# A change to a kernel

A Trainium2 kernel in raw Bass. Each change is traced through the code before it is run; then its result is given, and at the end why.

## The inputs

From the reference program:

~~~python
kernel_name = 'mk_conv_preact_d4_conv_nchw64_r2_9d4c15'
~~~

The reference program's inputs, by name, type and shape:

~~~text
x: float32 [2, 32, 64, 64]
L0_conv_conv_w: float32 [32, 32, 3, 3]
L0_conv_off_w: float32 [18, 32, 3, 3]
L0_conv_off_b: float32 [18]
L0_conv_mask_w: float32 [9, 32, 3, 3]
L0_conv_mask_b: float32 [9]
L0_conv_gamma: float32 [32]
L0_conv_beta: float32 [32]
L1_conv_weight: float32 [32, 32, 1, 1]
L1_conv_alpha_x: float32 []
L1_conv_alpha_w: float32 []
L2_conv_offset_w: float32 [18, 32, 3, 3]
L2_conv_offset_b: float32 [18]
L2_conv_deform_w: float32 [32, 32, 3, 3]
L2_conv_deform_b: float32 [32]
L3_conv_w1: float32 [32, 32]
L3_conv_b1: float32 [32]
L3_conv_w2: float32 [32, 32]
L3_conv_b2: float32 [32]
L3_conv_w3: float32 [32, 32]
L3_conv_b3: float32 [32]
~~~

## The kernel

This version passes the check below. Parts that the changes do not touch are left out, as marked.

~~~python
import concourse.bass as bass
from concourse import mybir
from contextlib import ExitStack
F32 = mybir.dt.float32
BF16 = mybir.dt.bfloat16
I32 = mybir.dt.int32
U32 = mybir.dt.uint32
ALU = mybir.AluOpType
ACT = mybir.ActivationFunctionType
AXIS_X = mybir.AxisListType.X
B, C, H, W = 2, 32, 64, 64
N = H * W
TAPS = 9
P = 128
TILES = N // P
# ... lines 16 to 19 left out
BLK = 512
NBLK = N // BLK
# ... lines 22 to 24 left out
IMG_ROWS = H + 4
CHUNK = 2 * P
TAP3 = 3 * P
OFFS = 3 * TAPS
# ... lines 29 to 37 left out
DENSE = 3
GATHERED = (TILES - 4 * DENSE, TILES)
FIRST_OF = (0, GATHERED[0])
# ... lines 41 to 51 left out
SCORES, SUMS, FREE, SAMPLES = 0, 4, 5, 7
def build(nc, x, off_w, off_b, conv_w, gamma, beta, l1_w, l1_ax, l1_aw, off2_w, off2_b, conv2_w, conv2_b,
          w123, b123, out):
    ctx = ExitStack()
    with ctx:
        def sb(name, shape, dt=F32):
            return ctx.enter_context(nc.sbuf_tensor(name, shape, dt))
        def sem(name):
            return ctx.enter_context(nc.semaphore(name))
        quad_table = [[nc.dram_tensor(f"quad_table_{d}_{b}", [QPIX, CORNERS * C], F32, kind="Internal").ap()
                       for b in range(B)] for d in range(DEFORMS)]
        pos_dram = [[nc.dram_tensor(f"positions_{b}_{h}", [P, BLK], F32, kind="Internal").ap() for h in range(2)]
                    for b in range(B)]
        band_dram = [nc.dram_tensor(f"bands_{k}", [P, BLK], F32, kind="Internal").ap() for k in range(3)]
        xs = sb("x_state", [B * C, N])
        x_of = [xs[C * b:C * b + C, :] for b in range(B)]
# ... lines 68 to 79 left out
        l1_normed_q, l1_tanh_q, l1_sign_q = (arena[:, B * N // 4 * k:B * N // 4 * (k + 1)]
                                             .rearrange("p (b n) -> p b n", b=B) for k in range(3))
        img_t = arena[:, 0:IMG_ROWS * C]
# ... lines 83 to 99 left out
        reach = sb("reach", [P, B + 2])
# ... lines 101 to 115 left out
        ident = sb("ident", [P, P])
# ... lines 117 to 123 left out
        l1_sb = sb("l1_sb", [P, 2, C])
# ... lines 125 to 135 left out
        psum = ctx.enter_context(nc.psum_tensor("psum", [P, 8, BLK], F32))
# ... lines 137 to 141 left out
        flat_0 = part(B * TILES * OFFS, B * 2 * BLK).rearrange("p (b h n) -> p b h n", b=B, h=2)
# ... lines 143 to 156 left out
        band_x, band_id = ([y_all[:, (2 * u + k) * chunk:(2 * u + k + 1) * chunk].rearrange("p (t n) -> p t n", t=3)
# ... lines 158 to 164 left out
        band_y, hat_y = ([flat_quads[:, values + (2 * k + u) * chunk:values + (2 * k + u + 1) * chunk]
                          .rearrange("p (t n) -> p t n", t=3) for u in range(2)] for k in range(2))
        f3 = [flat_quads[:, at:at + values].rearrange("p (t c) -> p t c", t=TILES)
              for at in (0, B * QPIX - values)]
# ... lines 169 to 175 stand in the diff
        quads_cleared = sem("quads_cleared"); pos_w_made = sem("pos_w_made")
        first_row_made = sem("first_row_made")
        dve = sem("dve_chain")
        var_ready = sem("var_ready"); dev_ready = sem("dev_ready"); norm_ready = sem("norm_ready")
        quads_ready = [sem(f"quads_ready_{b}") for b in range(B)]; convs = sem("convs_done"); convs_copied = sem("convs_copied")
        convs_turned = sem("convs_turned"); offs_ready = sem("offs_ready"); indexed = sem("indexed")
        rows_turned = sem("rows_turned"); rows_copied = sem("rows_copied")
        rows_stored = [[sem(f"rows_stored_{d}_{b}") for b in range(B)] for d in range(DEFORMS)]
        mask_ready = sem("mask_ready"); index_ready = sem("index_ready")
        l0_convs = sem("l0_convs"); l0_copied = sem("l0_copied"); l0_turned = sem("l0_turned"); l0_offs = sem("l0_offs")
        l0_masked = sem("l0_masked"); in_rows_ready = sem("in_rows_ready"); off_rows_ready = sem("off_rows_ready")
# ... lines 187 to 193 stand in the diff
        l0_samples = [sem(f"l0_samples_{b}") for b in range(B)]; l0_sample_turned = [sem(f"l0_sample_turned_{b}") for b in range(B)]
# ... lines 195 to 197 left out
        reach_ready = sem("reach_ready"); reach_turned = sem("reach_turned"); reach_known = sem("reach_known")
        affine_ready = sem("affine_ready"); conv_stat = sem("conv_stats_done")
        conv_rep_loaded = sem("conv_rep_loaded"); stack_made = sem("stack_made"); band_steps = sem("band_steps")
# ... lines 201 to 206 stand in the diff
        parts_added = sem("conv_parts_added"); dense_read = sem("dense_read")
# ... lines 208 to 211 left out
        l1_g = sem("l1_g"); l1_signs = sem("l1_signs"); l1_tanh = sem("l1_tanh"); l1_mm = sem("l1_mm")
# ... lines 213 to 229 left out
        def lin(n, scale=1, off=0):
            var, step, start = n
# ... lines 232 to 237 left out
        NORM_0, NORM_BN, NORM_1, NORM_2, NORM_3 = 0, 1, 2, 3, 4
        BOTH = slice(0, B * C)
        IMAGE = [slice(C * b, C * b + C) for b in range(B)]
        def pair_of(i):
            return (i, 1, 0)
        def slot_of(b, pair, u):
            var, step, start = pair
# ... lines 245 to 249 left out
        def tile_no(b, pair, u):
            var, step, start = pair
# ... lines 252 to 264 left out
        def rows_at(value, size=1):
            return slice(value, value + size) if isinstance(value, int) else bass.ds(value, size)
# ... lines 267 to 277 stand in the diff
                return op(dst, src, ACT.Identity, scale=scale, bias=bias)
# ... lines 279 to 286 stand in the diff
            for d, w in enumerate((off_w, off2_w)):
                for s, (sy, sx, cover) in enumerate(SHIFTS):
                    for dy, dx in cover:
                        q = 2 * dy + dx
                        sp.dma_start(off_w_sb[d][C * q:C * q + C, s, 0:OFFS - TAPS * d],
                                     w[sy + dy, sx + dx]).then_inc(consts_loaded, 16)
            for d, w in enumerate((conv_w, conv2_w)):
                sp.dma_start(conv_w_sb[d][:, :, :], w.rearrange("g p o -> p g o")).then_inc(consts_loaded, 16)
            for j, v in enumerate((gamma, beta)):
                sp.dma_start(col[0:C, j:j + 1], v).then_inc(consts_loaded, 16)
            for b in range(B):
                sp.dma_start(col[IMAGE[b], 2:3], conv2_b).then_inc(consts_loaded, 16)
            for j, v in enumerate((l1_ax, l1_aw)):
                sp.dma_start(alpha[:, j:j + 1], v.to_broadcast([P, 1])).then_inc(consts_loaded, 16)
# ... lines 301 to 315 stand in the diff
                    src = bass.AP(pos_dram[b][h].tensor, (C * g + 1) * BLK + at, [[0, W], [2 * BLK, TAPS], [1, CHUNK]])
                    sp.dma_start(pos_bc[W * b:W * b + W, m % 2, :, :], src).then_inc(pos_loaded[m % 2], 16)
            for r in range(4):
                sp.dma_start(conv_rep[C * r:C * r + C, :, :].rearrange("p (g t) o -> p g t o", g=3),
                             conv2_w.rearrange("g (t c) o -> c g t o", c=C)).then_inc(conv_rep_loaded, 16)
            def store_rows(b):
                for g0, g1 in ((0, 3), (3, 6), (6, 9)):
                    t0, t1 = 4 * g0, min(4 * g1, QTILES)
                    sp.wait_ge(rows_copied, 9 * b + g1)
# ... lines 325 to 327 left out
            sp.wait_ge(bands_made, 1)
            for src, dst in zip((band_pos, band_frac, band_no), band_dram):
                sp.dma_start(dst[:, :], src).then_inc(bands_dumped, 16)
            sp.wait_ge(bands_dumped, 48)
            sp.wait_ge(indexed, 1)
            sp.wait_ge(rows_turned, 9)
            sp.wait_ge(bands_turned, BAND_PAIRS)
            for m in range(STEPS // 3):
                if m == 1:
                    store_rows(1)
                    sp.wait_ge(indexed, B)
                    sp.wait_ge(rows_turned, 9 * B)
# ... lines 340 to 349 stand in the diff
                for dst, first, srcs in ((qa[b], 0, (hi, hi, mid, mid)), (ka[b], C, (hi, mid, hi, mid))):
                    for at, src in enumerate(srcs):
                        sp.dma_start(dst[C * at:C * at + C, :], src[first:first + C, :]).then_inc(spread_a[b], 16)
                if b:
                    sp.wait_ge(scored, KEY_PAIRS * NBLK * b)
                for dst, first, srcs in ((qb, 0, (hi, lo)), (kb, C, (lo, hi))):
                    for at, src in enumerate(srcs):
                        sp.dma_start(dst[C * at:C * at + C, :], src[first:first + C, :]).then_inc(spread_b[b], 16)
            for b in range(B):
                sp.wait_ge(x_final, NBLK * (b + 1))
                sp.dma_start(out[b].rearrange("c h w -> c (h w)"), x_of[b]).then_inc(out_stored, 16)
            sp.wait_ge(out_stored, 16 * B)
        @block.gpsimd
        def _(pool):
            steps = [0]
            def const(ins, ready=None):
                steps[0] += 1
                ins.then_inc(pool_steps, 1)
                pool.wait_ge(pool_steps, steps[0])
                if ready is not None:
                    pool.sem_inc(ready, 1)
# ... lines 371 to 389 left out
            for d in range(DEFORMS):
# ... lines 391 to 397 left out
                const(pool.memset(by_axis[C:C + 1, :, :, 1], 1.0))
                const(pool.memset(by_axis[2 * C:2 * C + 1, :, :, 0], 1.0))
            pool.wait_ge(bias_loaded, 32)
            for d in range(DEFORMS):
                width = OFFS - TAPS * d
# ... lines 403 to 411 stand in the diff
                const(pool.iota(minus_x[W * b:W * b + W, :], [[0, 1]], base=-1, channel_multiplier=-1,
                                allow_small_or_imprecise_dtypes=True))
            const(pool.iota(row_shift[:, 0:ROWS4], [[-1, ROWS4]], base=0, channel_multiplier=0,
                            allow_small_or_imprecise_dtypes=True))
            const(pool.memset(row_shift[:, ROWS4:], -1.5))
            const(pool.memset(ones[:, :], 1.0), consts_made)
# ... lines 418 to 431 left out
            def far_table():
                pool.wait_ge(img_ready, 4)
# ... lines 434 to 443 left out
                for b in range(B):
                    for q in range(CORNERS):
                        dy, dx = q // 2, q % 2
                        for y in range(0, H, 8):
                            at = ((y + 1 - dy) * PITCH + 1 - dx) * CORNERS * C + C * q
                            dst = bass.AP(quad_table[0][b].tensor, at,
                                          [[CORNERS * C, W], [PITCH * CORNERS * C, 8], [1, C]])
                            pool.dma_start(dst, img_t[W * b:W * b + W, (y + 2) * C:(y + 10) * C]
                                           .rearrange("p (y c) -> p y c", c=C)).then_inc(far_stored, 16)
# ... lines 453 to 462 stand in the diff
                    with pool.If(near == 0):
# ... lines 464 to 488 left out
        def _(v):
            count, block_count = [0], [0]
            def step(ins):
                count[0] += 1
                ins.then_inc(dve, 1)
                v.wait_ge(dve, count[0])
            def normalise(n, rows, known, gammas=None):
                v.bn_aggr(mv[rows, n, 0:2], known).then_inc(var_ready, 1)
                v.wait_ge(dev_ready, n + 1)
                if gammas is None:
                    step(v.reciprocal(norm[rows, n, 0:1], mv[rows, n, 2:3]))
                    v.scalar_tensor_tensor(norm[rows, n, 1:2], mv[rows, n, 0:1], -1.0, norm[rows, n, 0:1],
                                           ALU.mult, ALU.mult).then_inc(norm_ready, 1)
                else:
# ... lines 503 to 506 left out
                    v.tensor_tensor(norm[rows, n, 1:2], norm[rows, n, 1:2], gammas[1], ALU.add).then_inc(norm_ready, 1)
                v.wait_ge(norm_ready, n + 1)
            def block_stats(j):
                v.bn_stats(stats[:, j, :], xs[:, BLK * j:BLK * j + BLK]).then_inc(block_stat, 1)
                block_count[0] += 1
            def stats_of_blocks():
# ... lines 513 to 520 stand in the diff
                at, whole, whole_i, over = pos[b], floor_f[b], floor_i[b], above[b]
                for h in range(2):
# ... lines 523 to 534 left out
            def indices(b):
# ... lines 536 to 539 left out
                mine = slice(FIRST_OF[b], FIRST_OF[b] + GATHERED[b])
                held = GATHERED[b] * TAPS
# ... lines 542 to 552 left out
            def take_offsets_0(b):
# ... lines 554 to 558 left out
                last.then_inc(l0_offs, 1)
            per = TILES * TAPS
            def row_distances(b):
                v.wait_ge(l0_offs, b + 1)
# ... lines 563 to 567 left out
            def row_weights(b):
                v.wait_ge(off_rows_ready, b + 1)
                v.reduce_max(reach[:, b:b + 1], in_rows_off[:, per * b:per * (b + 1)], AXIS_X).then_inc(reach_ready, 1)
                if b:
                    v.wait_ge(reach_ready, B)
                    v.reduce_max(reach[:, B:B + 1], reach[:, 0:B], AXIS_X).then_inc(reach_ready, 1)
                v.wait_ge(hats_y_ready, b + 1)
                v.wait_ge(l0_masked, b + 1)
                hats = row_dist[:, per * b:per * (b + 1), :].rearrange("p (t k) j -> p t k j", t=TILES)
                v.tensor_tensor(
# ... lines 578 to 586 stand in the diff
            MIXED = (weighted, mixed_1)
            HALF = 2 * TAPS * C
# ... lines 589 to 618 left out
            def far_setup():
                far = [0]
                def far_step(ins):
                    far[0] += 1
                    ins.then_inc(far_steps, 1)
# ... lines 624 to 630 stand in the diff
                                             offs_0[:, b, :, 0:2 * TAPS], 0.0, float(H + 1), ALU.max, ALU.min))
# ... lines 632 to 672 left out
            def l0_group_stats(g):
                var, stp, start = g
                v.wait_ge(l0_outs_read, lin(g, 4, 4))
                v.bn_stats(conv_stats[:, :, :].rearrange("p j k -> p (j k)")[:, rows_at(lin(g, 6), 6)],
                           g2[:, rows_at(lin(g, BLK), BLK)]).then_inc(conv_stat, 1)
# ... lines 678 to 720 left out
            def finish(b, pair, u):
# ... lines 722 to 724 left out
                here = slice(at, at + P) if isinstance(at, int) else bass.ds(at, P)
# ... lines 726 to 746 left out
            def place_bands():
# ... lines 748 to 753 left out
                v.memset(band_img[W:2 * W, BAND_PAIRS - 1, (BAND_ROWS - 2) * C:], 0.0).then_inc(bands_cleared, 1)
# ... lines 755 to 766 left out
                for q in range(3):
                    mine = slice(C * q, C * q + C)
                    last = v.tensor_copy(stack[mine, :], ident[mine, mine])
# ... lines 770 to 776 stand in the diff
                    last = v.scalar_tensor_tensor(band_sel[:, n % 2, j, :], band_id[n // 3 % 2][:, n % 3, :],
                                                  band_cols[:, j:j + 1], band_x[n // 3 % 2][:, n % 3, :],
# ... lines 779 to 786 left out
            def finish_dense(i):
                v.wait_ge(parts_added, i + 1)
                j = NBLK - DENSE + i
                here = slice(BLK * j, BLK * j + BLK)
                v.scalar_tensor_tensor(x_of[0][:, here], psum[0:C, ADDED_BANK, :], col[0:C, 2:3], x_of[0][:, here],
                                       ALU.add, ALU.add).then_inc(dense_read, 1)
                v.wait_ge(dense_read, i + 1)
# ... lines 794 to 801 stand in the diff
                    tile = TILE_AT.get(n)
# ... lines 803 to 824 left out
            def add_relu():
                for q in range(4):
                    here = slice(N // 4 * q, N // 4 * (q + 1))
                    v.wait_ge(bn_out, q + 1)
                    v.tensor_tensor(xs[:, here], xs[:, here], ys[:, here], ALU.add).then_inc(relu_added, 1)
# ... lines 830 to 835 left out
            def l1_normed():
# ... lines 837 to 839 left out
                for b in range(B):
# ... lines 841 to 844 left out
                    last.then_inc(l1_g, 1)
            def l1_sign_ste(b):
                v.wait_ge(l1_tanh, b + 1)
                step(v.tensor_tensor(l1_sign_q[:, b, :], l1_sign_q[:, b, :], l1_tanh_q[:, b, :], ALU.subtract))
                v.tensor_tensor(l1_sign_q[:, b, :], l1_sign_q[:, b, :], l1_tanh_q[:, b, :], ALU.add).then_inc(l1_signs, 1)
            def l1_add_out():
                done = []
                for h in range(2):
                    v.wait_ge(l1_mm, B + h + 1)
                    for q in range(4):
                        j = 2 * q + h
                        here = slice(BLK * j, BLK * j + BLK)
                        v.tensor_tensor(xs[:, here], xs[:, here], psum[0:B * C, j, :], ALU.add).then_inc(l1_added, 1)
# ... lines 858 to 870 left out
            def split(b, j):
                here = slice(BLK * j, BLK * j + BLK)
# ... lines 873 to 894 left out
            def prepare_image_1(j, s):
# ... lines 896 to 901 left out
                if (j, s) == (NBLK - 2, 2):
# ... lines 903 to 905 left out
                    v.scalar_tensor_tensor(norm[rows, n, 1:2], mv[rows, n, 0:1], -1.0, norm[rows, n, 0:1],
                                           ALU.mult, ALU.mult).then_inc(norm_ready, 1)
                    v.wait_ge(norm_ready, n + 1)
# ... lines 909 to 935 left out
            def maxima_row(b, j):
                v.wait_ge(nm_mm, lin(queries(b, j), 1, 1))
                at = lin(j, BLK)
                here = slice(at, at + BLK) if isinstance(at, int) else bass.ds(at, BLK)
                v.tensor_copy(qb[2 * C:2 * C + SPLITS, here], psum[2 * C:2 * C + SPLITS, FREE, :]).then_inc(nm_rows, 1)
            def sum_part(b, j, k):
# ... lines 942 to 955 left out
                else:
                    v.wait_ge(sum_steps, lin(q, SUM_STEPS, 7))
                    at = lin(j, BLK)
                    here = slice(at, at + BLK) if isinstance(at, int) else bass.ds(at, BLK)
                    v.tensor_tensor(x_of[b][:, here], x_of[b][:, here], quotient, ALU.add).then_inc(x_final, 1)
# ... lines 961 to 993 left out
            def attention(b):
# ... lines 995 to 1008 left out
                    attend(b, (0, 0, NBLK - 1), last=True)
# ... lines 1010 to 1018 stand in the diff
            some_quads(0)
# ... lines 1020 to 1026 stand in the diff
            for b in range(B):
                last = v.tensor_copy(stats[0:C, NBLK * b:NBLK * b + NBLK, :], conv_stats[IMAGE[b], :, :])
            step(last)
            normalise(NORM_BN, IMAGE[0], stats[0:C, :, :], (col[0:C, 0:1], col[0:C, 1:2]))
# ... lines 1031 to 1041 left out
            for b in range(B):
                l1_sign_ste(b)
# ... lines 1044 to 1049 stand in the diff
                if b == 0:
                    place_bands()
# ... lines 1052 to 1057 left out
                          lambda: maxima_row(0, first)]])
            attention(0)
# ... lines 1060 to 1065 stand in the diff
                act.activation(mv[rows, n, 2:3], mv[rows, n, 1:2], ACT.Sqrt, bias=eps[rows, :]).then_inc(dev_ready, 1)
            def other_quads(d):
                n = NORM_2 if d else NORM_0
                deviation(n, BOTH)
# ... lines 1070 to 1094 stand in the diff
                mine = slice(TILES * TAPS * b, TILES * TAPS * (b + 1))
                act.wait_ge(in_rows_ready, b + 1)
                act.activation(in_rows_off[:, mine], in_rows[:, mine], ACT.Abs, bias=row_shift[:, 4:5])\
                    .then_inc(off_rows_ready, 1)
# ... lines 1099 to 1104 stand in the diff
            def distances_x(n):
                m, u = n // 2, n % 2
                act.wait_ge(pos_loaded[m % 2], 16 * B * (m // 2 + 1))
                if n >= 2:
                    act.wait_ge(rows_mixed, 3 * (n - 1))
                act.activation(hat_x[:, u, :, :], pos_bc[:, m % 2, :, P * u:P * u + P], ACT.Abs, bias=minus_x[:, :])\
                    .then_inc(dist_x, 1)
            def hats_x(n):
                act.wait_ge(dist_x, n + 1)
                flat = hat_x[:, n % 2, :, :].rearrange("p k n -> p (k n)")
                act.activation(flat, flat, ACT.Relu, scale=-1.0, bias=ones[:, 0:1]).then_inc(hat_x_ready, 1)
            def take_vals(n, b):
                act.wait_ge(l0_sample_turned[b], n + 1)
                act.activation(vals[:, b, :], psum[0:3 * C, TURN_BANK[b], 0:TAP3], ACT.Identity).then_inc(l0_vals[b], 1)
# ... lines 1119 to 1131 left out
            def rows(b):
                if b:
                    act.wait_ge(rows_stored[1][b - 1], 48)
                for g in range(9):
                    act.wait_ge(rows_turned, 9 * b + g + 1)
                    m = min(4, QTILES - 4 * g)
                    act.activation(quad_rows[:, 4 * g:4 * g + m, :].rearrange("p t e -> p (t e)"),
                                   psum[:, ROW_BANK + (9 * b + g) % 4, 0:m * P], ACT.Identity).then_inc(rows_copied, 1)
# ... lines 1140 to 1144 left out
            def copy_bands():
                for j in range(BAND_PAIRS):
                    act.wait_ge(bands_turned, j + 1)
                    width = BAND_ROWS * C
                    halves = [(slice(0, P), width)] if j < BAND_PAIRS - 1 else \
                        [(slice(0, W), width), (slice(W, P), width - 2 * C)]
                    for part_of, width in halves:
                        last = act.activation(band_img[part_of, j, 0:width], psum[part_of, TURNED_BANK + j, 0:width],
                                              ACT.Identity)
# ... lines 1154 to 1164 stand in the diff
                        last = act.activation(hat_y[y % 2][:, m, :], band_y[y // 3 % 2][:, y % 3, :], ACT.Abs,
# ... lines 1166 to 1174 left out
            def copy_parts(i):
                act.wait_ge(band_convs, TAPS * (i + 1))
                act.activation(conv_parts, psum[0:3 * C, PARTS_BANK, :], ACT.Identity).then_inc(parts_copied, 1)
# ... lines 1178 to 1197 left out
            def l1_tanh_and_sign(b):
                act.wait_ge(l1_g, b + 1)
                act.activation(l1_tanh_q[:, b, :], l1_normed_q[:, b, :], ACT.Tanh, scale=alpha[:, 0:1])
                act.activation(l1_sign_q[:, b, :], l1_normed_q[:, b, :], ACT.Sign).then_inc(l1_tanh, 1)
            def high_part(b, j):
                act.wait_ge(f_mm, NBLK * b + j + 1)
                act.activation(parts[:, 0, BLK * j:BLK * j + BLK], psum[0:2 * C, split_bank(b, j), :], ACT.Identity)
                act.activation(f3_flat[:, BLK * j:BLK * j + BLK], psum[2 * C:3 * C, split_bank(b, j), :],
                               ACT.Identity).then_inc(f_hi, 1)
            def l3_high():
# ... lines 1208 to 1211 left out
                act.activation(x_of[0], x_of[0], ACT.Identity, scale=one_more[IMAGE[0], :],
                               bias=norm[IMAGE[0], NORM_3, 1:2]).then_inc(residuals, 1)
            def prepare_image_1(j, s):
# ... lines 1215 to 1218 left out
                if j == NBLK - 2 and 4 <= s < 8:
                    act.wait_ge(norm_ready, n + 1)
# ... lines 1221 to 1231 left out
            def copy_sums(b, j):
                var, stp, start = j
                act.wait_ge(summed, lin((var, stp, start + NBLK * b), KEY_PAIRS, KEY_PAIRS))
                act.activation(att_halves, psum[:, SUMS, :], ACT.Identity).then_inc(sums_copied, 1)
# ... lines 1236 to 1250 left out
            def attention(b):
# ... lines 1252 to 1265 left out
                    attend(b, (0, 0, NBLK - 1))
# ... lines 1267 to 1283 stand in the diff
            act.activation(l1_tmp[:, 2, :], l1_tmp[:, 0, :], ACT.Sign).then_inc(l1w_tanh, 1)
            act.wait_ge(affine_ready, 1)
            for q in range(4):
                here = slice(N // 4 * q, N // 4 * (q + 1))
                act.activation(ys[:, here], g2[:, here], ACT.Relu, scale=bn_affine[:, 0:1], bias=bn_affine[:, 1:2])\
# ... lines 1289 to 1301 left out
        def _(pe):
            pe.wait_ge(consts_loaded, N_CONST)
            pe.wait_ge(ident_made, 1)
            def offsets_half(d, b, h, bank):
                grid = quads[:, b, 0:GRID * PITCH].rearrange("p (y x) -> p y x", x=PITCH)
                for s, (sy, sx, _) in enumerate(SHIFTS):
                    for g in range(4):
                        y = 8 * (4 * h + g) + sy
                        pe.matmul(psum[C * g:C * g + C, bank, :].rearrange("p (y x) -> p y x", x=W),
                                  off_w_sb[d][:, s, :], grid[:, y:y + 8, sx:sx + W], start=s == 0, stop=False)
                for g in range(4):
# ... lines 1313 to 1323 stand in the diff
                    for t in range(4):
                        last = pe.transpose(psum[:, 2 * b + h, P * t:P * t + P], flat_0[:, b, h, P * t:P * t + P],
                                            ident[:, :])
                    last.then_inc(l0_turned, 1)
            def turn_image(b):
                picked = ident[:, :].rearrange("p (q c) -> p q c", q=CORNERS)[:, 0:CORNERS:2, :]
                for m in range(H // 2):
                    at = (2 * m + 1) * PITCH + 1
                    last = pe.matmul(psum[W * b:W * b + W, 4 + m // 8, 2 * C * (m % 8):2 * C * (m % 8 + 1)]
                                     .rearrange("p (q c) -> p q c", q=2), quads[:, b, at:at + W], picked,
                                     start=True, stop=True)
# ... lines 1335 to 1345 stand in the diff
                    pe.wait_ge(hat_x_ready, n + 1)
# ... lines 1347 to 1378 left out
            def sample_l0():
# ... lines 1380 to 1389 left out
                for b in range(B):
# ... lines 1391 to 1397 stand in the diff
                        turn_bands()
# ... lines 1399 to 1491 left out
            def pairs(b, beside):
                for i in range(len(beside)):
# ... lines 1494 to 1510 stand in the diff
            def l3_projections():
# ... lines 1512 to 1519 left out
            def turn_values(b, h):
                pe.wait_ge(f_hi, NBLK * b + 2 * h + 2)
                wait(pe, f3_ready, 5 * b + h - 1)
                here = slice(2 * C, 3 * C)
# ... lines 1524 to 1565 left out
            def attend(b, j, first=False, last=False, tiles=False, prepare=None):
# ... lines 1567 to 1569 left out
                here = slice(at, at + BLK) if isinstance(at, int) else bass.ds(at, BLK)
# ... lines 1571 to 1579 left out
                for s in range(KEY_PAIRS):
# ... lines 1581 to 1583 left out
                    dst = [psum[:, SCORES + 2 * (s % 2) + h, :] for h in range(2)]
# ... lines 1585 to 1616 left out
            def attention(b):
# ... lines 1618 to 1629 left out
                else:
                    with pe.Fori(1, NBLK - 1) as j:
                        attend(b, (j, 1, 0))
# ... lines 1633 to 1646 stand in the diff
                rows(b)
# ... lines 1648 to 1686 left out
~~~

## The check

Each version is built for the chip and then run in the instruction-level simulator with its race detector on. The run must end, and the outputs must be finite and agree with the reference within bounds. A version can fail by a data race, a semaphore race, a deadlock, NaN or inf, wrong values, a read of memory that it has not written, or a refusal by the build. The simulator fills memory that was never written with NaN and refuses most reads of bytes that still belong to an earlier tile.

## Change 1, to the kernel above

~~~diff
--- before.py
+++ after.py
@@ -169,7 +169,7 @@
         g3 = (g2, flat_quads[0:2 * C, values:values + N])
         f3_flat = arena[2 * C:3 * C, 0:N]
         remainder = [scratch[0:2 * C, (5 + u) * BLK:(6 + u) * BLK] for u in range(2)]
-        consts_loaded = sem("consts_loaded"); x_loaded = [sem(f"x_loaded_{b}") for b in range(B)]
+        consts_loaded = sem("consts_loaded"); x_loaded = [sem(f"x_loaded_{h}") for h in range(2)]
         out_stored = sem("out_stored")
         bias_loaded = sem("bias_loaded")
         weights_cleared = sem("weights_cleared"); consts_made = sem("consts_made"); pool_steps = sem("pool_steps"); ident_made = sem("ident_made")
@@ -187,7 +187,7 @@
         dist_ready = sem("dist_ready"); hats_y_ready = sem("hats_y_ready")
         row_w_ready = sem("row_w_ready"); img_turned = sem("img_turned"); img_ready = sem("img_ready")
         img_padded = sem("img_padded")
-        pos_dumped = [sem(f"pos_dumped_{b}") for b in range(B)]
+        pos_dumped = [[sem(f"pos_dumped_{b}_{h}") for h in range(2)] for b in range(B)]
         pos_loaded = [sem(f"pos_loaded_{u}") for u in range(2)]
         dist_x = sem("dist_x_done"); hat_x_ready = sem("hat_x_ready"); rows_mixed = sem("rows_mixed")
         weighed = [sem(f"rows_weighed_{b}") for b in range(B)]; halved = [sem(f"rows_halved_{b}") for b in range(B)]
@@ -201,6 +201,7 @@
         bands_made = sem("bands_made"); bands_dumped = sem("bands_dumped"); bands_turned = sem("bands_turned")
         bands_cleared = sem("bands_cleared")
         bands_copied = sem("bands_copied"); bands_loaded = [sem(f"bands_loaded_{u}") for u in range(2)]
+        first_bands = sem("first_bands_loaded")
         band_dist_x = sem("band_dist_x"); band_hat_x = sem("band_hat_x"); band_dist_y = sem("band_dist_y")
         band_hat_y = sem("band_hat_y"); selected = sem("bands_selected"); band_rows = sem("band_rows_done")
         band_prods = sem("band_products"); band_convs = sem("band_convs"); parts_copied = sem("conv_parts_copied")
@@ -267,11 +268,12 @@
         def merged_pair(j, t):
             var, step, start = j
             return (var, 2 * step, 2 * start + FIRST_MERGED + t // 2), t % 2
-        def quad_write(op, q, d, b, on_scalar=False):
+        QUADS_READY = (5, 4)
+        def quad_write(op, q, d, b, on_scalar=False, y0=0, y1=H):
             dy, dx = q // 2, q % 2
             dst = quads[C * q:C * q + C, b, 0:GRID * PITCH].rearrange("p (y x) -> p y x", x=PITCH)
-            dst = dst[:, 1 - dy:1 - dy + H, 1 - dx:1 - dx + W]
-            src = x_of[b].rearrange("p (y x) -> p y x", x=W)
+            dst = dst[:, 1 - dy + y0:1 - dy + y1, 1 - dx:1 - dx + W]
+            src = x_of[b].rearrange("p (y x) -> p y x", x=W)[:, y0:y1, :]
             n = NORM_2 if d else NORM_0
             scale, bias = norm[IMAGE[b], n, 0:1], norm[IMAGE[b], n, 1:2]
             if on_scalar:
@@ -279,8 +281,10 @@
             return op(dst, src, scale, bias, ALU.mult, ALU.add)
         @block.sync
         def _(sp):
-            for b in range(B):
-                sp.dma_start(x_of[b], x[b].rearrange("c h w -> c (h w)")).then_inc(x_loaded[b], 16)
+            for h in range(2):
+                for b in range(B):
+                    here = slice(N // 2 * h, N // 2 * (h + 1))
+                    sp.dma_start(x_of[b][:, here], x[b].rearrange("c h w -> c (h w)")[:, here]).then_inc(x_loaded[h], 16)
             sp.dma_start(off_b_row[:, 0, :], off_b).then_inc(bias_loaded, 16)
             sp.dma_start(off_b_row[:, 1, 0:2 * TAPS], off2_b).then_inc(bias_loaded, 16)
             sp.wait_ge(weights_cleared, DEFORMS)
@@ -301,15 +305,19 @@
             sp.dma_start(l1_tmp[:, 0, :], l1_w).then_inc(consts_loaded, 16)
             sp.dma_start(w123_sb[0:C, :], w123).then_inc(consts_loaded, 16)
             sp.dma_start(w123_sb[C:C + 1, :], b123).then_inc(consts_loaded, 16)
-            for b in range(B):
-                for h in range(2):
-                    sp.wait_ge(l0_copied, 2 * b + h + 1)
-                    sp.dma_start(pos_dram[b][h][:, :], flat_0[:, b, h, :]).then_inc(pos_dumped[b], 16)
+            def dump_positions(b, h):
+                sp.wait_ge(l0_copied, 2 * b + h + 1)
+                sp.dma_start(pos_dram[b][h][:, :], flat_0[:, b, h, :]).then_inc(pos_dumped[b][h], 16)
+            dump_positions(0, 0)
+            dump_positions(0, 1)
+            dump_positions(1, 0)
             for m in range(PAIRS):
-                if m < 2:
-                    sp.wait_ge(pos_dumped[0], 32)
-                    sp.wait_ge(pos_dumped[1], 32)
-                else:
+                if m == 1:
+                    dump_positions(1, 1)
+                if m % 8 == 0:
+                    for b in range(B):
+                        sp.wait_ge(pos_dumped[b][m // 8], 16)
+                if m >= 2:
                     sp.wait_ge(dist_x, 2 * (m - 1))
                 h, g, at = m // 8, m // 2 % 4, CHUNK * (m % 2)
                 for b in range(B):
@@ -340,10 +348,11 @@
                 if m >= 2:
                     sp.wait_ge(selected, 3 * (m - 1))
                     sp.wait_ge(band_hat_y, 3 * (m - 1))
-                row = C * (4 - DENSE + m // 3) + 6 * (m % 3)
-                for k, dst, from_x in ((0, band_x, 1), (1, band_y, 0), (2, band_id, 0)):
-                    src = bass.AP(band_dram[k].tensor, (row + from_x) * BLK, [[0, P], [2 * BLK, 3], [1, BLK]])
-                    sp.dma_start(dst[m % 2], src).then_inc(bands_loaded[m % 2], 16)
+                for taps, loaded in (((0, 1), first_bands), ((1, 3), bands_loaded[0])) if m == 0 else (((0, 3), bands_loaded[m % 2]),):
+                    row, held = C * (4 - DENSE + m // 3) + 6 * (m % 3) + 2 * taps[0], taps[1] - taps[0]
+                    for k, dst, from_x in ((0, band_x, 1), (2, band_id, 0), (1, band_y, 0)):
+                        src = bass.AP(band_dram[k].tensor, (row + from_x) * BLK, [[0, P], [2 * BLK, held], [1, BLK]])
+                        sp.dma_start(dst[m % 2][:, taps[0]:taps[1], :], src).then_inc(loaded, 16)
             for b in range(B):
                 sp.wait_ge(f_parts, b + 1)
                 hi, mid, lo = (parts[:, s, :] for s in range(SPLITS))
@@ -403,9 +412,6 @@
                 const(pool.tensor_tensor(pos_w[0:1, d, :, 0:width], pos_w[0:1, d, :, 0:width],
                                          off_b_row[:, d, None, 0:width].to_broadcast([1, 8, width]), ALU.add),
                       pos_w_made)
-            pool.wait_ge(norm_ready, NORM_0 + 1)
-            for b, q in ((0, 3), (1, 2), (1, 3)):
-                const(quad_write(pool.tensor_scalar, q, 0, b), quads_ready[b])
             const(pool.iota(first_row[:, :, :], [[2, TILES], [1, 3], [0, 3]], base=-1, channel_multiplier=0,
                             allow_small_or_imprecise_dtypes=True), first_row_made)
             for b in range(B):
@@ -453,10 +459,6 @@
                             stored += 16
                             pool.wait_ge(far_stored, stored)
             for d in range(DEFORMS):
-                if d:
-                    pool.wait_ge(norm_ready, NORM_2 + 1)
-                    for b, q in ((0, 3), (1, 2), (1, 3)):
-                        const(quad_write(pool.tensor_scalar, q, 1, b), quads_ready[b])
                 if d == 0:
                     pool.wait_ge(reach_known, 1)
                     near = pool.value_load(in_reach[0:1, 0:1], min_val=0, max_val=1)
@@ -513,8 +515,8 @@
                 v.wait_ge(block_stat, block_count[0])
                 return stats[:, 0:NBLK, :]
             def some_quads(d):
-                for b, q in ((0, 0), (0, 1), (1, 0)):
-                    quad_write(v.tensor_scalar, q, d, b).then_inc(quads_ready[b], 1)
+                for b, q, y0, y1 in ((0, 0, 0, H), (0, 1, 0, H), (0, 3, 0, H // 2), (1, 0, 0, H), (1, 3, 0, H)):
+                    quad_write(v.tensor_scalar, q, d, b, y0=y0, y1=y1).then_inc(quads_ready[b], 1)
             def corners(b):
                 width = 2 * TAPS
                 o = offs_1[:, b, :].rearrange("p (t c) -> p t c", c=width)
@@ -578,9 +580,13 @@
                     row_w[:, per * ROWS4 * b:per * ROWS4 * (b + 1)].rearrange("p (t k j) -> p t k j", t=TILES, j=ROWS4),
                     hats, offs_0[:, b, :, 2 * TAPS:, None].to_broadcast([P, TILES, TAPS, ROWS4]), ALU.mult)\
                     .then_inc(row_w_ready, 1)
+            def copy_image():
+                v.wait_ge(img_turned, B)
+                for m in range(2, 4):
+                    v.tensor_copy(img_t[:, 2 * C + BLK * m:2 * C + BLK * (m + 1)], psum[:, 4 + m, :]).then_inc(img_ready, 1)
             def find_reach():
                 v.wait_ge(reach_turned, 1)
-                step(v.reduce_max(reach[0:1, B + 1:B + 2], psum[0:1, 7, 0:P], AXIS_X))
+                step(v.reduce_max(reach[0:1, B + 1:B + 2], psum[0:1, 0, TAP3:TAP3 + P], AXIS_X))
                 v.tensor_scalar(in_reach[:, :], reach[0:1, B + 1:B + 2], 1.5, None, ALU.is_le).then_inc(reach_known, 1)
                 v.wait_ge(reach_known, 1)
                 v.wait_ge(row_w_ready, B)
@@ -624,7 +630,8 @@
                     v.wait_ge(far_steps, far[0])
                 v.wait_ge(consts_made, 3)
                 for b in range(B):
-                    v.wait_ge(pos_dumped[b], 32)
+                    for h in range(2):
+                        v.wait_ge(pos_dumped[b][h], 16)
                 for b in range(B):
                     mine = slice(TILES * b, TILES * b + TILES)
                     far_step(v.tensor_scalar(far_pos.rearrange("p (t c) -> p t c", t=TILES),
@@ -770,7 +777,7 @@
                 last.then_inc(stack_made, 1)
             def select_bands(n):
                 v.wait_ge(band_hat_x, n + 1)
-                v.wait_ge(bands_loaded[n // 3 % 2], 48 * (n // 6 + 1))
+                v.wait_ge(*((bands_loaded[n // 3 % 2], 48 * (n // 6 + 1)) if n else (first_bands, 48)))
                 if n >= 2:
                     v.wait_ge(band_rows, ROW_SETS * (n - 1))
                 for j in range(BAND_PAIRS):
@@ -794,8 +801,6 @@
                 kept = stats[IMAGE[0], :, :].rearrange("p j k -> p (j k)")
                 v.bn_stats(kept[:, 6 * j:6 * j + 6], x_of[0][:, here]).then_inc(finished_stat, 1)
             def dense_and_tiles():
-                v.wait_ge(bands_loaded[0], 48)
-                v.wait_ge(consts_made, 7)
                 select_bands(0)
                 before = None
                 for n in range(STEPS):
@@ -1010,9 +1015,9 @@
                 for k in range(len(SUM_AT)):
                     sum_part(b, (0, 0, NBLK - 1), k)
                 v.wait_ge(x_final, NBLK * (b + 1))
-            for b in range(B):
-                v.wait_ge(x_loaded[b], 16)
             for j in range(NBLK):
+                if j % (NBLK // 2) == 0:
+                    v.wait_ge(x_loaded[2 * j // NBLK], 16 * B)
                 block_stats(j)
             normalise(NORM_0, BOTH, stats_of_blocks())
             v.wait_ge(quads_cleared, 1)
@@ -1020,7 +1025,9 @@
             for b in range(B):
                 take_offsets_0(b)
                 row_distances(b)
+            for b in range(B):
                 row_weights(b)
+            copy_image()
             find_reach()
             sample_l0()
             v.wait_ge(conv_stat, NBLK)
@@ -1044,6 +1051,7 @@
             l1_add_out()
             normalise(NORM_2, BOTH, stats_of_blocks())
             some_quads(1)
+            v.wait_ge(consts_made, 7)
             for b in range(B):
                 corners(b)
                 indices(b)
@@ -1060,6 +1068,7 @@
             attention(1)
         @block.scalar
         def _(act):
+            act.preload_act_table(ACT.Sqrt)
             act.wait_ge(consts_made, 1)
             def deviation(n, rows):
                 act.wait_ge(var_ready, n + 1)
@@ -1070,25 +1079,24 @@
                 act.wait_ge(norm_ready, n + 1)
                 if d == 0:
                     act.wait_ge(quads_cleared, 1)
-                for b, q in ((0, 2), (1, 1)):
-                    quad_write(act.activation, q, d, b, on_scalar=True).then_inc(quads_ready[b], 1)
+                for b, q, y0, y1 in ((0, 2, 0, H), (0, 3, H // 2, H), (1, 1, 0, H), (1, 2, 0, H)):
+                    quad_write(act.activation, q, d, b, on_scalar=True, y0=y0, y1=y1).then_inc(quads_ready[b], 1)
             def copy_offsets(b):
                 for h in range(2):
                     act.wait_ge(convs, 2 * b + h + 1)
                     act.activation(flat_0[:, b, h, :], psum[:, 2 * b + h, :], ACT.Identity).then_inc(convs_copied, 1)
                     if b == 1 and h == 0:
                         copy_bands()
-            def copy_offsets_0(b):
-                for h in range(2):
-                    act.wait_ge(l0_convs, 2 * b + h + 1)
-                    act.activation(flat_0[:, b, h, :], psum[:, 2 * b + h, :], ACT.Identity).then_inc(l0_copied, 1)
+            def copy_offsets_0(b, h):
+                act.wait_ge(l0_convs, 2 * b + h + 1)
+                act.activation(flat_0[:, b, h, :], psum[:, 2 * b + h, :], ACT.Identity).then_inc(l0_copied, 1)
             def mask(b):
                 act.wait_ge(l0_offs, b + 1)
                 o = offs_0[:, b, :, 2 * TAPS:]
                 act.activation(o, o, ACT.Sigmoid).then_inc(l0_masked, 1)
             def copy_image():
                 act.wait_ge(img_turned, B)
-                for m in range(4):
+                for m in range(2):
                     act.activation(img_t[:, 2 * C + BLK * m:2 * C + BLK * (m + 1)], psum[:, 4 + m, :], ACT.Identity)\
                         .then_inc(img_ready, 1)
             def hats_y(b):
@@ -1099,6 +1107,8 @@
                 for j in range(ROWS4):
                     last = act.activation(row_dist[:, mine, j], in_rows[:, mine], ACT.Abs, bias=row_shift[:, j:j + 1])
                 last.then_inc(dist_ready, 1)
+                if b == 0:
+                    copy_offsets_0(1, 1)
                 act.wait_ge(dist_ready, b + 1)
                 flat = row_dist[:, mine, :].rearrange("p n j -> p (n j)")
                 act.activation(flat, flat, ACT.Relu, scale=-1.0, bias=ones[:, 0:1]).then_inc(hats_y_ready, 1)
@@ -1154,11 +1164,11 @@
                     last.then_inc(bands_copied, 1)
             def hats_of_bands(x, y):
                 if x < STEPS:
-                    act.wait_ge(bands_loaded[x // 3 % 2], 48 * (x // 6 + 1))
+                    act.wait_ge(*((bands_loaded[x // 3 % 2], 48 * (x // 6 + 1)) if x else (first_bands, 48)))
                     across = band_x[x // 3 % 2][:, x % 3, :]
                     act.activation(across, across, ACT.Abs, bias=minus_x[:, :]).then_inc(band_dist_x, 1)
                 if 0 <= y < STEPS:
-                    act.wait_ge(bands_loaded[y // 3 % 2], 48 * (y // 6 + 1))
+                    act.wait_ge(*((bands_loaded[y // 3 % 2], 48 * (y // 6 + 1)) if y else (first_bands, 48)))
                     if y >= 2:
                         act.wait_ge(band_prods, ROW_SETS * (y - 1))
                     for m in range(ROW_SETS):
@@ -1267,17 +1277,19 @@
                 act.wait_ge(sum_steps, SUM_STEPS * (NBLK * (b + 1) - 2) + 2)
                 copy_sums(b, (0, 0, NBLK - 1))
             other_quads(0)
-            copy_offsets_0(0)
+            copy_offsets_0(0, 0)
+            copy_offsets_0(0, 1)
+            copy_offsets_0(1, 0)
             mask(0)
             act.wait_ge(consts_made, 2)
             hats_y(0)
-            copy_offsets_0(1)
-            copy_image()
             mask(1)
             hats_y(1)
-            for n in range(2):
-                distances_x(n)
-                hats_x(n)
+            distances_x(0)
+            hats_x(0)
+            copy_image()
+            distances_x(1)
+            hats_x(1)
             sample_l0()
             deviation(NORM_BN, IMAGE[0])
             act.activation(l1_tmp[:, 1, :], l1_tmp[:, 0, :], ACT.Tanh, scale=alpha[0:C, 1:2])
@@ -1313,11 +1325,10 @@
                     last = pe.matmul(psum[C * g:C * g + C, bank, :], pos_w[:, d, 4 * h + g, :], ramps[:, :],
                                      start=False, stop=True)
                 return last
-            def offsets_0(b):
-                pe.wait_ge(quads_ready[b], 4)
+            def offsets_0(b, h):
+                pe.wait_ge(quads_ready[b], QUADS_READY[b])
                 pe.wait_ge(pos_w_made, DEFORMS)
-                for h in range(2):
-                    offsets_half(0, b, h, 2 * b + h).then_inc(l0_convs, 1)
+                offsets_half(0, b, h, 2 * b + h).then_inc(l0_convs, 1)
             def turn_offsets_0(b):
                 for h in range(2):
                     pe.wait_ge(l0_copied, 2 * b + h + 1)
@@ -1335,11 +1346,11 @@
                 last.then_inc(img_turned, 1)
             def turn_reach():
                 pe.wait_ge(reach_ready, B + 1)
-                pe.wait_ge(img_ready, 4)
-                pe.transpose(psum[0:1, 7, 0:P], reach[:, B:B + 1], ident[:, :]).then_inc(reach_turned, 1)
+                pe.wait_ge(l0_offs, B)
+                pe.transpose(psum[0:1, 0, TAP3:TAP3 + P], reach[:, B:B + 1], ident[:, :]).then_inc(reach_turned, 1)
             def mix_rows(n, ky):
                 if n == 0 and ky == 0:
-                    pe.wait_ge(l0_offs, B)
+                    pe.wait_ge(reach_known, 1)
                     pe.wait_ge(img_ready, 4)
                     pe.wait_ge(img_padded, 1)
                 if ky == 0:
@@ -1391,7 +1402,7 @@
                     turn_0(TILES - 1, b)
                 convolve_0(TILES - 1)
             def offsets(b):
-                pe.wait_ge(quads_ready[b], 8)
+                pe.wait_ge(quads_ready[b], 2 * QUADS_READY[b])
                 for h in range(2):
                     offsets_half(1, b, h, 2 * b + h).then_inc(convs, 1)
                     if b == 1 and h == 0:
@@ -1494,17 +1505,18 @@
                     do_pair(b, pair_of(i))
                     for work in beside[i]:
                         work()
-            def l1_products(b):
+            def l1_products(b, k):
                 pe.wait_ge(l1w_ready, 1)
-                pe.wait_ge(l1_signs, b + 1)
+                pe.wait_ge(l1_signs if k else l1_g, b + 1)
+                src = l1_sign_q if k else l1_normed_q
                 for h in range(2):
                     here = slice(BLK * h, BLK * h + BLK)
-                    for k, src in enumerate((l1_normed_q, l1_sign_q)):
-                        for q in range(4):
-                            mine = slice(C * q, C * q + C)
-                            last = pe.matmul(psum[IMAGE[b], 2 * q + h, :], l1_sb[mine, k, :], src[mine, b, here],
-                                             start=k == 0, stop=k == 1)
-                    last.then_inc(l1_mm, 1)
+                    for q in range(4):
+                        mine = slice(C * q, C * q + C)
+                        last = pe.matmul(psum[IMAGE[b], 2 * q + h, :], l1_sb[mine, k, :], src[mine, b, here],
+                                         start=k == 0, stop=k == 1)
+                    if k:
+                        last.then_inc(l1_mm, 1)
             def project(b, j):
                 pe.matmul(psum[0:3 * C, split_bank(b, j), :], w123_sb[:, :], g3[b][0:C + 1, BLK * j:BLK * j + BLK],
                           start=True, stop=True).then_inc(f_mm, 1)
@@ -1633,14 +1645,19 @@
                     attend(b, (0, 0, NBLK - 1), last=True)
                 weigh(b, (0, 0, NBLK - 1), KEY_PAIRS - 1)
             first = (0, 0, 0)
+            offsets_0(0, 0)
+            offsets_0(0, 1)
+            offsets_0(1, 0)
+            turn_offsets_0(0)
+            offsets_0(1, 1)
+            turn_offsets_0(1)
             for b in range(B):
-                offsets_0(b)
                 turn_image(b)
-                turn_offsets_0(b)
             turn_reach()
             sample_l0()
-            for b in range(B):
-                l1_products(b)
+            for k in range(2):
+                for b in range(B):
+                    l1_products(b, k)
             for b in range(B):
                 offsets(b)
                 turn_offsets(b)
~~~

### Trace

1. Hunks in order.
- `x_loaded` is per half `h`; `pos_dumped[b][h]`; new `first_bands`.
- `quad_write` gains rows `y0:y1`; `QUADS_READY = (5, 4)`.
- SP: x is loaded in column halves; `dump_positions` is reordered; band loads for `m == 0` are split, order k = 0, 2, 1.
- Pool: both `quad_write` blocks and their `norm_ready` waits go.
- DVE: `some_quads` has five writes; new `copy_image` (banks 6, 7); `find_reach` reads `psum[0:1, 0, 384:512]`; `far_setup` waits; `select_bands(0)` waits on `first_bands`; `consts_made >= 7` moves; `x_loaded` waits; `row_weights` gets its own loop.
- ACT: `preload_act_table`; four quad writes; `copy_offsets_0(b, h)`; `copy_image` on banks 4, 5; new order.
- PE: `offsets_0(b, h)`; `turn_reach` to bank 0; `mix_rows` waits on `reach_known`; `l1_products(b, k)`; new order.

2. `x_loaded[h]` gets two DMAs, 32 in all. DVE waits `16 * B` = 32 at j = 0 (index 0) and j = 4 (index `8 // 8` = 1). Block 4 starts at column 2048 = N/2. Both waits are full totals, so a partial count cannot meet them.

3. Quads. Image 0: DVE (0,0), (0,1), (0,3, rows 0:32); ACT (0,2), (0,3, rows 32:64): five increments. Image 1: DVE q 0, 3; ACT q 1, 2: four. These equal `QUADS_READY`, and `offsets` waits 10 and 8. For q = 3, dy = 1, so the destination rows are 0:32 and 32:64, disjoint. DVE is behind `normalise`'s `v.wait_ge(norm_ready, n + 1)` and `quads_cleared`; ACT has the same two waits. Second-round increments follow `NORM_2`, far behind the PE's first waits. The removed Pool writes passed `quads_ready[b]` as `ready`, so `consts_made` counts are untouched and `steps[0]` adjusts itself.

4. Is there a cycle in the new layer-0 order? PE: offsets (0,0), (0,1), (1,0) give `l0_convs` 1 to 3; ACT copies give `l0_copied` 1 to 3. `turn_offsets_0(0)` needs 1, 2; `offsets_0(1, 1)` gives `l0_convs` 4; `turn_offsets_0(1)` needs 3, 4. ACT: `mask(0)` needs `l0_offs >= 1` from `take_offsets_0(0)`; `hats_y(0)` needs `in_rows_ready >= 1` from `row_distances(0)`, which DVE issues before `take_offsets_0(1)`. Inside `hats_y(0)`, `copy_offsets_0(1, 1)` needs `l0_convs >= 4`, already reachable, and gives `l0_copied` 4. The PE turns, DVE takes image 1, ACT runs `mask(1)`, `hats_y(1)`, and DVE runs both `row_weights`. Every wait has its increment upstream.

5. PSUM in that phase. Offsets use banks `2 * b + h` = 0 to 3, one each; each transpose into a bank waits for the ACT copy out of it. `turn_image` writes banks `4 + m // 8` = 4 to 7, unused before in the printed code. ACT copies banks 4, 5 and DVE banks 6, 7, both after `img_turned >= B`, into disjoint columns of `img_t`; `img_ready` totals 4, the value that `mix_rows` and `far_table` wait for.

6. `turn_reach` into bank 0, columns 384:512. The transposed offsets there are read by `take_offsets_0(0)`, closed by `pe.wait_ge(l0_offs, B)`. `find_reach` reads after `reach_turned`. The next PE writes, in `mix_rows`, wait `reach_known >= 1`, raised after the stepped `reduce_max`; this also implies `l0_offs >= B`, the dropped wait. ACT's `distances_x(0)` before `copy_image` needs `pos_loaded[0]`, which rests on SP only.

7. Positions. m = 0 waits `pos_dumped[b][0] >= 16`, m = 8 waits `pos_dumped[b][1]`; the source is `pos_dram[b][m // 8]`. Each semaphore has one DMA. `dump_positions(1, 1)` at m = 1 waits `l0_copied >= 4`, reachable by step 4. `pos_loaded[0] >= 32` is the total of m = 0; m = 2 adds only after `dist_x >= 2`. For the later overwrite of `flat_0` by `copy_offsets`, SP's waits at m = 0 and 8 precede loads that ACT's `distances_x` waits for, which orders the dumps first.

8. Bands. m = 0: tap 0 gives 48 on `first_bands`, taps 1:3 give 48 on `bands_loaded[0]`. Steps n = 1, 2 wait `48 * (n // 6 + 1)` = 48; n = 6 waits 96 after m = 2. The row offset `2 * taps[0]` matches the step `2 * BLK`. m = 2 issues only after `selected >= 3` and `band_hat_y >= 3`, past the 48 waits. `consts_made >= 7` moves earlier on DVE; Pool's printed constants wait on `bias_loaded` only. Whether other DVE work in lines 803 to 824 used the dropped `bands_loaded[0]` wait is left out.

9. `l1_products` accumulation. k = 0 starts, per image, eight groups in banks `2 * q + h` = 0 to 7, on partitions 0:32 or 32:64. The Trainium skill, "PSUM — Partial Sum Buffer", states that a starting matmul clears bits per bank and quadrant, so image 1's starts leave image 0's bits alone. The k = 0 pass waits `l1_g >= b + 1`, the producer of `l1_normed_q`. `l1_mm` runs 1, 2, 3, 4 as before; `B + h + 1` = 3, 4 frees the even, then the odd banks.

10. Does the earlier start of k = 0 overtake PSUM readers of layer 0? `l1_g` is raised by DVE in `l1_normed`, placed in left-out lines 1031 to 1041, after the `conv_stat >= NBLK` wait; `l0_group_stats` waits `l0_outs_read`. The k = 0 matmuls read `l1_normed_q` while ACT also only reads it.

11. Do two row tiles write one bank together? Operands sit at partitions `C * q`, so q is the row tile. Within one image the eight matmuls go to eight banks; bank `2 * q + h` is only ever written from row tile q, for both images and both k. The same skill page forbids different row tiles on one bank; images differ by column tile, which it allows. No bank receives two row tiles here.

12. Neighbours on ACT. `copy_offsets_0(1, 1)` sits between the `dist_ready` increment and its wait, touching `flat_0[:, 1, 1]` and bank 3 only; the wait `dist_ready >= b + 1` still precedes the Relu. The PE may be writing banks 0, 1 earlier or 4 to 7 later, never bank 3 until `l0_copied >= 4`. `img_t` is an arena view; the DVE writes start at the same `img_turned >= B` as ACT's did, but that count now no longer passes through ACT's own earlier work. The other arena views of that phase are left out. `act.preload_act_table(ACT.Sqrt)` is one more call of a method on which the Trainium skill does not say anything; the table load before each activation that needs one is placed by the compiler.

13. Weighing. Counts for quads, positions, bands and `l1_mm` agree, and no cycle appears. The riskiest new access is the reach transpose into bank 0 and its read, closed by `pe.wait_ge(l0_offs, B)` before and `pe.wait_ge(reach_known, 1)` after. The remaining doubt is a race in left-out lines, around `img_t` or the dropped band wait. The version is expected to pass.

Verdict before the run: it passes the check (chance of passing: 66 in 100).

### Result

The version passed the check. It also gave the right result on a Trainium2 chip.

## Why change 1 passed

A near version failed with a data race:

~~~text
PsumBankConflict: PSUM bank conflict (core 0): PE WRITE(psum) and the earlier DVE READ(psum) both use PSUM bank 0, partitions 0-31, and nothing orders them: the earlier instruction is DVE instruction #30 and engine PE is only synchronized with DVE instructions through #29.
Prior Instruction I-1086 : DVE TensorReduce wait:S[reach_turned]>=1 out=[dt.float32@reach_set+3:[[4, 1], [1, 1]]] in=[dt.float32@psum_set+384:[[4096, 1], [1, 128]]] op=AluOpType.max axis=AxisListType.X  update:S[dve_chain]++1
[cut]
~~~

From that version to this one:

~~~diff
--- before.py
+++ after.py
@@ -802,5 +802,4 @@
                 v.bn_stats(kept[:, 6 * j:6 * j + 6], x_of[0][:, here]).then_inc(finished_stat, 1)
             def dense_and_tiles():
-                v.wait_ge(consts_made, 7)
                 select_bands(0)
                 before = None
@@ -1053,4 +1052,5 @@
             normalise(NORM_2, BOTH, stats_of_blocks())
             some_quads(1)
+            v.wait_ge(consts_made, 7)
             for b in range(B):
                 corners(b)
@@ -1351,5 +1351,5 @@
             def mix_rows(n, ky):
                 if n == 0 and ky == 0:
-                    pe.wait_ge(l0_offs, B)
+                    pe.wait_ge(reach_known, 1)
                     pe.wait_ge(img_ready, 4)
                     pe.wait_ge(img_padded, 1)
~~~

The weakest place is the reach transpose, which the change moves from bank 7 to `psum[0:1, 0, TAP3:TAP3 + P]`. DVE reads it in `find_reach`, and the PE goes on to `mix_rows`. The deciding rule comes from the Trainium skill, "PSUM — Partial Sum Buffer": two engines in one bank and quadrant must be ordered, even on different columns.

The message names the earlier access: the `reduce_max` that waits on `reach_turned`, at offset 384 = `TAP3`, 128 elements. The later PE write is cut off; it is likely the first matmul of `mix_rows`, whose body is left out. The near version waited `l0_offs >= B` there, which DVE raises in `take_offsets_0`, before `find_reach`, so the read stayed unordered.

Here `pe.wait_ge(reach_known, 1)` closes it. `reach_known` is raised by the `tensor_scalar` that follows `step(v.reduce_max(...))`, and `step` waits on `dve` for the reduce to complete. The offsets readers of bank 0 stay ordered, since `turn_reach` waits `l0_offs >= B` and `reach_known` follows `reach_turned`.

The original kernel also had `l0_offs` in `mix_rows`; there the read was in bank 7, outside the conflicting bank. The skill page says such a collision on the chip raises an error and corrupts reads; no chip run of the near version is shown.

The trace in hindsight. The forecast was right. Step 6 decided it: it named `pe.wait_ge(l0_offs, B)` before the bank 0 transpose and `pe.wait_ge(reach_known, 1)` after the read, the line that the near version lacked. Two steps hold false statements, and neither changes the verdict. Step 6 says that `pos_loaded[0]` rests on SP only, but the loads of m = 0 follow three `dump_positions` calls, which wait for ACT's `l0_copied` up to 3; ACT raises those counts before `distances_x(0)`, so no cycle arises. Step 12 says that `img_turned` no longer passes through ACT's earlier work, but `turn_image` now follows `turn_offsets_0(1)`, which waits `l0_copied >= 4`. Step 12 also omits bank 2, which the PE may write while ACT copies bank 3. Step 6 rested on left-out lines for the banks that `mix_rows` writes, step 4 for the waits of `take_offsets_0` and `row_distances`, step 10 for where `l1_normed` is called. The pass settles, for the checker, the doubts of steps 8 and 12: the dropped `bands_loaded[0]` wait and the DVE writes to `img_t`.

To carry over. When a small PSUM result moves into another bank, check that the next PE write to that bank and quadrant waits on a semaphore raised after the new reader completes, even where the columns differ. A wait written for the bank's earlier readers does not cover a reader issued later.
